# Window attention, an iterated curvature flow on images, and a convolution chain

A Trainium2 kernel in raw Bass, and a series of changes to it. Each change is traced through the code, then its result is given.

`build` runs three stages one after another through DRAM scratch: `attention_stage`, `surface_stage` and `conv_chain`. In `surface_stage` every slot s lets the PE run up to three matmul phases into two four-bank PSUM tensors, where slot s and phase p use `ps[(s + p) % 2]`; the scalar and vector engines copy, clip and combine the derivative fields in the same slot or later ones, and the gpsimd queue adds sums by accumulating DMA. `conv_chain` streams row groups through four convolutions, with rings `image` and `middle` in SBUF and two-slot buffers `hidden`, `deep` and `outs`. Each engine has its own in-order program, and counting semaphores such as `made_ac`, `copied_ac`, `taken_ac`, `out_done` and `stored` order the engines against each other.

## The inputs

The reference program's inputs, by name, type and shape:

~~~text
x: float32 [4, 16, 512, 512]
L0_conv_pos_w: float32 [16, 1, 3, 3]
L0_conv_pos_b: float32 [16]
L0_conv_alpha1: float32 [1, 1, 16]
L0_conv_beta1: float32 [1, 1, 16]
L0_conv_color1: float32 [16, 16]
L0_conv_qkv_w: float32 [48, 16]
L0_conv_qkv_b: float32 [48]
L0_conv_proj_w: float32 [16, 16]
L0_conv_proj_b: float32 [16]
L0_conv_alpha2: float32 [1, 1, 16]
L0_conv_beta2: float32 [1, 1, 16]
L0_conv_color2: float32 [16, 16]
L0_conv_fc1_w: float32 [64, 16]
L0_conv_fc1_b: float32 [64]
L0_conv_fc2_w: float32 [16, 64]
L0_conv_fc2_b: float32 [16]
L1_conv_alpha_param: float32 []
L1_conv_beta_param: float32 []
L2_conv_w1: float32 [16, 16, 3, 3]
L2_conv_b1: float32 [16]
L2_conv_w2: float32 [16, 16, 3, 3]
L2_conv_b2: float32 [16]
L3_conv_w1: float32 [16, 16, 3, 3]
L3_conv_b1: float32 [16]
L3_conv_w2: float32 [16, 16, 3, 3]
L3_conv_b2: float32 [16]
~~~

## The kernel

This version passes the check below. Parts that the changes do not touch are left out, as marked.

~~~python
from contextlib import ExitStack
import concourse.bass as bass
from concourse import mybir
F32 = mybir.dt.float32
F32R = mybir.dt.float32r
ALU = mybir.AluOpType
ACT = mybir.ActivationFunctionType
AX = mybir.AxisListType
STEPS = 10
def attention_stage(nc, x, dst, wt, DST_PAD=2):
    P = 128
    B, C, HP, WP = x.shape
    H, W = HP - 2, WP - 2
    WS = 8
    N = WS * WS
    HEADS, HD = 2, C // 2
    WR = P // C
    WC = 8
    CW = WC * WS
    T = WC * N
    RG = WR // 2
    SROWS = WR * WS
    STRIPS, PAIRS = H // SROWS, W // (2 * CW)
    BODIES = B * STRIPS * PAIRS
    CHUNKS = 2 * BODIES
    with ExitStack() as ctx:
        def sb(n, shape):
            return ctx.enter_context(nc.sbuf_tensor("att_" + n, shape, F32))
        def sem(n):
            return ctx.enter_context(nc.semaphore("att_" + n))
        def psum(n, shape):
            return ctx.enter_context(nc.psum_tensor("att_" + n, shape, F32))
# ... lines 33 to 79 left out
        STEPS_OF_CONV = 10
        TAPS = [(1, 1)] + [(dy, dx) for dy in range(3) for dx in range(3) if (dy, dx) != (1, 1)]
        def wait(eng, s, value):
            if not isinstance(value, int) or value > 0:
                eng.wait_ge(s, value)
# ... lines 85 to 93 left out
        def there(c):
            return not isinstance(c, int) or 0 <= c < CHUNKS
        def after(eng, *users):
            for s, c in users:
                if there(c):
                    eng.wait_ge(s, c + 1)
                    return
        block = ctx.enter_context(nc.Block())
        @block.sync
        def _(sp):
            for t, name in ((color, "color"), (qkv_raw, "qkv"), (fc1_raw, "fc1"), (w_proj, "proj"), (w_fc2, "fc2"),
                            (ident, "ident"), (vec, "vec"), (pick, "pick"), (minus, "minus")):
                sp.dma_start(t[:], wt[name]).then_inc(w_in, 16)
            def place(k, n):
                return k // (STRIPS * n), (k // n) % STRIPS, k % n
            def load(i, par):
                b, s, c = place(i, 2 * PAIRS)
                wait(sp, conv_step, (i - 1) * STEPS_OF_CONV)
                for w in range(WR):
                    src = x[bass.ds(b, 1), :, bass.ds(s * SROWS + w * WS, WS + 2), bass.ds(c * CW, CW + 2)]
                    sp.dma_start(xin[w * C:(w + 1) * C, par, :, :], src.rearrange("a c r w -> (a c) r w")).then_inc(x_in[par], 16)
            def store(k, half):
                b, s, c = place(k, PAIRS)
                sp.wait_ge(row_copied, (k + 1) * 2)
                for w in range(WR):
                    to = dst[bass.ds(b, 1), :, bass.ds(s * SROWS + w * WS + DST_PAD, WS), bass.ds(c * (2 * CW), 2 * CW)]
                    sp.dma_start(to.rearrange("a c r w -> (a c) r w"),
                                 out_rows[w * C:(w + 1) * C, half, :, :]).then_inc(out_stored[half], 16)
            for i in range(7):
                load(i, i % 2)
            with sp.Fori(0, (BODIES - 4) // 2) as k:
                for half in range(2):
                    load(k * 4 + half * 2 + 7, 1)
                    store(k * 2 + half, half)
                    load(k * 4 + half * 2 + 8, 0)
            load(CHUNKS - 1, 1)
            for k in range(BODIES - 4, BODIES):
                store(k, k % 2)
            for half in range(2):
                sp.wait_ge(out_stored[half], 16 * WR * (BODIES // 2))
        @block.tensor
        def _(pe):
# ... lines 136 to 147 left out
            WH = WC // 2
# ... lines 149 to 163 left out
            def turn_max(i):
                if not there(i):
                    return
                pe.wait_ge(max_done, i * 2 + 2)
                wait(pe, mx_copied, i)
                pe.transpose(ps_t[:, :], mx[:, :, :].rearrange("p g k -> p (g k)"), ident[:, :]).then_inc(mx_turned, 1)
# ... lines 170 to 224 left out
            def query(i, turn4):
                if not there(i):
                    return
                pe.wait_ge(conv_step, (i + 1) * STEPS_OF_CONV)
                after(pe, (v_split, i - 1))
                pe.matmul(ps_m[1], w_qkv[:, 0, :], xs[:, turn4, :], start=True, stop=True).then_inc(q_made, 1)
            def key(i, turn4):
                if not there(i):
                    return
                after(pe, (rec_made, i - 2), (k_split, i - 1))
                pe.matmul(ps_m[0], w_qkv[:, 1, :], xs[:, turn4, :], start=True, stop=True).then_inc(k_made, 1)
            def value(i, turn4):
                if not there(i):
# ... lines 238 to 254 left out
            def project(i):
                if not there(i):
                    return
                pe.wait_ge(o_done, i + 1)
                after(pe, (y_done, i - 1), (k_split, i + 2))
                pe.matmul(ps_m[0], w_proj[:, :], o_sb[:, :], start=True, stop=True).then_inc(proj_made, 1)
# ... lines 261 to 398 left out
            def top(i, half):
                if not there(i):
                    return
                dve.wait_ge(s_made, i * 2 + (half + 1))
                dve.tensor_reduce(mx[:, :, half * WC:(half + 1) * WC], ps_w[:, :, :].rearrange("p g (k m) -> p g k m", m=N),
                                  AX.X, ALU.max).then_inc(max_done, 1)
            def copy_max(i):
                if not there(i):
                    return
                dve.wait_ge(mx_turned, i + 1)
                wait(dve, t_made, i * 2)
                dve.tensor_copy(mx_t[:, :], ps_t[:, :]).then_inc(mx_copied, 1)
# ... lines 411 to 445 left out
def attention_weights(a):
    import numpy as np
    C, WR, HID = 16, 8, 64
    f = np.float32
    def blocks(m):
        i, o = m.shape
        z = np.zeros((WR, i, WR, o), m.dtype)
        for r in range(WR):
            z[r, :, r, :] = m
        return z.reshape(WR * i, WR * o)
    def tile(v):
        return np.tile(np.asarray(v).reshape(-1), 128 // np.asarray(v).size).reshape(128, 1)
# ... lines 458 to 462 left out
    vec = np.concatenate(
        [np.tile(a["pos_w"].reshape(C, 9), (WR, 1)), tile(a["pos_b"]), tile(a["alpha1"]), tile(a["beta1"]), tile(a["alpha2"]),
# ... lines 465 to 480 left out
def surface_consts():
    import numpy as np
    R = 64
# ... lines 484 to 490 left out
    for taps, div, weights in profiles.values():
        r = len(taps) // 2
        band = np.zeros((R, R), np.float32)
        for m in range(R):
# ... lines 495 to 499 left out
    return np.tile(np.stack(mats, axis=1).astype(np.float32), (2, 1, 1))
def surface_stage(nc, x1, u10, mats, alpha_in, beta_in, STEPS):
    P = 128
    IMAGES, HP, W = x1.shape
    HALO = 2
    H = HP - 2 * HALO
    R = 64
    OWN = R - 2 * HALO
    KT = 4
    REST = H - 2 * KT * OWN - 2 * HALO
    BLOCK = REST + 2 * HALO
    GI = 8
    HI = GI // 2
    GROUPS = IMAGES // GI
    UNITS = HI * KT + 1
    FIRST = HI // 2
    REST_UNIT = FIRST * KT
    TOTAL = GROUPS * STEPS * UNITS
    NM = mats.shape[1]
    EPS = 1e-6
    DT = 0.01
    TW = 2 * W
    UX = [(-1, 0), (1, 1)]
    UY = [(-1, 2), (0, 3), (1, 2)]
    UXX = [(-2, 4), (0, 5), (2, 4)]
    ONE = 6
    TOP = [OWN * b for b in range(KT)]
    REST_TOP = TOP[-1] + OWN
    TOP += [REST_TOP + REST + OWN * b for b in range(KT)]
    OWNED = [(0 if b == 0 else HALO, R if b == 2 * KT - 1 else R - HALO) for b in range(2 * KT)]
    LOW, HIGH = slice(0, R), slice(R, P)
    CROSSED = [(LOW, HIGH), (HIGH, LOW)]
    STRAIGHT = [(LOW, LOW), (HIGH, HIGH)]
    def unit0(j):
        return j * KT + (1 if j >= FIRST else 0)
    with ExitStack() as ctx:
        def sb(name, shape, dt=F32):
            return ctx.enter_context(nc.sbuf_tensor(name, shape, dt))
        def sem(name):
            return ctx.enter_context(nc.semaphore(name))
        u = sb("surf_u", [P, UNITS, 2, W + 4])
        matf = sb("surf_matf", [P, NM, R])
        ab = sb("surf_ab", [P, 2])
        absab = sb("surf_absab", [P, 2])
# ... lines 544 to 546 left out
        D_FIELDS = ["m", "q0", "q1", "p0", "p1", "B0", "B1", "A0", "A1", "C0", "C1"]
        R_FIELDS = ["q20", "q21", "p20", "p21", "B20", "B21", "Ha0", "Ha1", "Hc0", "Hc1", "mB0", "mB1",
                    "nK0", "nK1", "rK0", "rK1", "rH0", "rH1"]
        deriv = sb("surf_deriv", [P, len(D_FIELDS), TW + 2])
        rest = sb("surf_rest", [P, len(R_FIELDS), TW])
        ds = sb("surf_ds", [P, 2, W + 4])
        ps = [ctx.enter_context(nc.psum_tensor(f"surf_ps{i}", [P, 4, W], F32)) for i in range(2)]
        init_loaded, init_set, init_done = (sem(n) for n in ("init_loaded", "init_set", "init_done"))
        batches, moved, unit_ready, updated = sem("batches"), sem("moved"), sem("unit_ready"), sem("updated")
        made_pb, made_qn, made_ac = sem("made_pb"), sem("made_qn"), sem("made_ac")
        copied_pb, copied_q, copied_ac = sem("copied_pb"), sem("copied_q"), sem("copied_ac")
        clipped_pb, clipped_q, clipped_ac, taken_ac = sem("clipped_pb"), sem("clipped_q"), sem("clipped_ac"), sem("taken_ac")
        squared, m_done, hac_done, mbnk_done = (
            sem(n) for n in ("squared", "m_done", "hac_done", "mbnk_done"))
# ... lines 561 to 563 left out
        k_made, k_clipped, h_made, h_clipped, ds_clipped = (
            sem(n) for n in ("k_made", "k_clipped", "h_made", "h_clipped", "ds_clipped"))
        taps_begun, sums_begun = sem("taps_begun"), sem("sums_begun")
        def wait(eng, s, value):
            if not isinstance(value, int) or value > 0:
                eng.wait_ge(s, value)
        def here(unit):
            return not isinstance(unit, int) or 0 <= unit < TOTAL
        def place(name, par):
            names, t, pad = (D_FIELDS, deriv, 1) if name in "mqpABC" else (R_FIELDS, rest, 0)
            return names.index(name if name == "m" else f"{name}{par}"), t, pad
        def field(name, par=0, rows=slice(0, P), lo=0, n=TW):
            i, t, pad = place(name, par)
            return t[rows, i, pad + lo:pad + lo + n]
        def pair(a, pa, b, pb, lo=0, n=TW):
            (i, t, pad), (j, _, _) = place(a, pa), place(b, pb)
            return t[:, i:j + 1:j - i, pad + lo:pad + lo + n]
        def triple(a, b, c, par):
            (i, t, pad), (j, _, _), (k, _, _) = place(a, par), place(b, par), place(c, par)
            return t[:, i:k + 1:j - i, pad:pad + TW]
        def made_in(s, phase):
            return ps[(s + phase) % 2]
        CROSS, DIAG = 0, 1
        def by_dve(par):
            return W
        def bank(par, phase, side, t):
            return 2 * t + side if phase == 2 and by_dve(1 - par) else 2 * side + t
        def made_side(par, phase, side):
            lo = bank(par, phase, side, 0)
            assert bank(par, phase, side, 1) == lo + 1
            return made_in(par, phase)[:, lo:lo + 2, :].rearrange("p t w -> p (t w)")
        def made_both(par, phase, lo=0, n=TW):
            if n < TW:
                assert lo % W == 0 and n == W
                b = bank(par, phase, CROSS, lo // W)
                assert bank(par, phase, DIAG, lo // W) == b + 1
                return made_in(par, phase)[:, b:b + 2, :]
            return made_in(par, phase)[:, :, :].rearrange("p (s t) w -> p s (t w)", s=2)
        def flat(ap):
            return ap.rearrange("p t w -> p (t w)")
        def every_slot(slot, eng, last):
            for s in range(8):
                slot(s, s % 2)
            with eng.Fori(8, TOTAL, 2) as s:
                slot(s, 0)
                slot(s + 1, 1)
            for s in range(TOTAL, last):
                slot(s, s % 2)
        block = ctx.enter_context(nc.Block())
        @block.sync
        def _(sp):
# ... lines 615 to 618 left out
            def landed(c):
                sp.wait_ge(moved, c)
                sp.sem_inc(batches, 1)
            def load_pair(g, j):
                for t in range(2):
                    img = g * GI + (j + t * HI)
                    for b in range(2 * KT):
                        sp.dma_start(u[R * (b % 2):R * (b % 2) + R, unit0(j) + b // 2, t, 2:W + 2],
                                     x1[bass.ds(img, 1), HALO + TOP[b]:HALO + TOP[b] + R, :].rearrange("a p w -> p (a w)")).then_inc(moved, 16)
            def load_rests(g):
                for t in range(2):
                    for j in range(HI):
                        img = g * GI + (j + t * HI)
                        sp.dma_start(u[j * BLOCK:(j + 1) * BLOCK, REST_UNIT, t, 2:W + 2],
                                     x1[bass.ds(img, 1), HALO + REST_TOP:HALO + REST_TOP + BLOCK, :].rearrange("a p w -> p (a w)")).then_inc(moved, 16)
            def store_pair(g, j):
                for t in range(2):
# ... lines 636 to 646 left out
            def edge_rows(j):
                a, b = unit0(j), unit0(j) + KT - 1
                sp.dma_start(u[0:1, a], u[1:2, a]).then_inc(moved, 16)
                sp.dma_start(u[P - 1:P, b], u[P - 2:P - 1, b]).then_inc(moved, 16)
                return 2
# ... lines 652 to 679 left out
            EX = 16 * (6 * HI + 4 * HI)
            STEP_A = REST_UNIT + 1
            def exchange(done, before):
# ... lines 683 to 697 left out
                sp.sem_inc(unit_ready, UNITS - STEP_A + 1)
            def boundary(g, done, before, load):
                c = before
                for j in range(HI):
# ... lines 702 to 722 left out
            BD = 16 * (2 * (loads_pair * HI + rests) + 2 * HI)
            GROUP_MOVES = (STEPS - 1) * EX + BD
# ... lines 725 to 734 left out
        def _(pe):
            pe.wait_ge(init_loaded, 48)
            def run(par, phase, crossed, straight):
                dst = made_in(par, phase)
                (taps, k), (terms, fields) = crossed, straight
                n = max(len(taps), len(terms))
                for i in range(n):
                    for t in range(2):
                        if taps:
                            off, mat = taps[i]
                            for rows, out in CROSSED:
                                mm = pe.matmul(dst[out, bank(par, phase, CROSS, t), :], matf[rows, mat, :], u[rows, k, t, off + 2:off + 2 + W],
                                               start=(i == 0), stop=(i == n - 1))
                        if terms:
                            off, mat = terms[i]
                            for rows, out in STRAIGHT:
                                mm = pe.matmul(dst[out, bank(par, phase, DIAG, t), :], matf[rows, mat, :],
                                               field(*fields[i], rows=rows, lo=t * W + off, n=W),
                                               start=(i == 0), stop=(i == n - 1))
                return mm
            def slot(s, k, par):
                o = 1 - par
                new = not isinstance(s, int) or s < TOTAL
                old = not isinstance(s, int) or 1 <= s <= TOTAL
                total = not isinstance(s, int) or 3 <= s <= TOTAL + 2
                none = ([], None)
                q_old = [("q", o)] * 3
                if new or old:
                    if new:
                        pe.wait_ge(unit_ready, s + 1)
                    wait(pe, copied_q, s)
                    wait(pe, h_made, s - 3)
                    pe.sem_inc(taps_begun, 1)
                    run(par, 0, (UX, k) if new else none, (UX, q_old) if old else none).then_inc(made_pb, 1)
                if new or total:
                    wait(pe, copied_ac, s if new or old else TOTAL + 1)
                    wait(pe, taken_ac, s if new or old else TOTAL + 1)
                    if total:
                        wait(pe, h_made, s - 4)
                        wait(pe, mbnk_done, s - 2)
                    pe.sem_inc(taps_begun, 1)
                    run(par, 1, (UY, k) if new else none,
                        ([(0, ONE)] * 3, [("Ha", o), ("Hc", o), ("mB", o)]) if total else none).then_inc(made_qn, 1)
                if new or old:
                    wait(pe, copied_pb, s + 1)
                    pe.sem_inc(taps_begun, 1)
                    run(par, 2, (UXX, k) if new else none, (UY, q_old) if old else none).then_inc(made_ac, 1)
            for s in range(2 * UNITS):
                slot(s, s % UNITS, s % 2)
            with pe.Fori(2 * UNITS, TOTAL, 6 * UNITS) as s:
                for k in range(6 * UNITS):
                    slot(s + k, k % UNITS, k % 2)
            for s in range(TOTAL, TOTAL + 3):
                slot(s, s % UNITS, s % 2)
        @block.scalar
        def _(act):
            act.preload_act_table_set("natural_log_exp_and_others")
            def copy(par, phase, crossed, straight, lo=0):
                if crossed and straight:
                    n = TW - lo
                    return act.activation(pair(*crossed, *straight, lo, n), made_both(par, phase, lo, n), ACT.Copy)
                side, f = (CROSS, crossed) if crossed else (DIAG, straight)
                if lo:
                    return act.activation(field(*f, lo=lo, n=W), made_in(par, phase)[:, bank(par, phase, side, 1), :], ACT.Copy)
                return act.activation(field(*f), made_side(par, phase, side), ACT.Copy)
            def slot(s, par):
                o = 1 - par
                if here(s - 1) or here(s - 2):
                    act.wait_ge(made_ac, s)
                    wait(act, mbnk_done, s - 2)
                    copy(o, 2, ("A", o) if here(s - 1) else None, ("C", par) if here(s - 2) else None, by_dve(par)).then_inc(copied_ac, 1)
                if here(s - 2):
                    act.wait_ge(clipped_q, s - 1)
                    act.wait_ge(clipped_pb, s)
                    wait(act, nk_sum, (s - 3) * 16)
                    act.activation(triple("q2", "p2", "B2", par), triple("q", "p", "B", par), ACT.Square).then_inc(squared, 1)
                if here(s - 3):
                    act.wait_ge(g_sum, (s - 2) * 16)
                    wait(act, ds_clipped, s - 4)
                    act.activation(field("rH", o), field("q2", o), ACT.Ln, bias=1.0 + EPS).then_inc(g_ln, 1)
                if here(s) or here(s - 1):
                    act.wait_ge(made_pb, s + 1)
                    if here(s - 2):
                        wait(act, squared, s - 1)
                    wait(act, m_done, min(s - 1, TOTAL) if isinstance(s, int) else s - 1)
                    copy(par, 0, ("p", par) if here(s) else None, ("B", o) if here(s - 1) else None).then_inc(copied_pb, 1)
                if here(s - 3):
                    act.wait_ge(g_ln, s - 2)
                    act.activation(field("rH", o), field("rH", o), ACT.Exp, scale=1.5).then_inc(g_pow, 1)
                if here(s - 3):
                    act.wait_ge(g_pow, s - 2)
                    act.activation(field("rH", o), field("rH", o), ACT.Ln, bias=EPS, scale=2.0).then_inc(pow_ln, 1)
                    act.wait_ge(pow_ln, s - 2)
                    act.activation(field("rH", o), field("rH", o), ACT.Exp, scale=-1.0).then_inc(rh_done, 1)
                if here(s):
                    act.wait_ge(made_qn, s + 1)
                    copy(par, 1, ("q", par), None).then_inc(copied_q, 1)
                if here(s - 3):
                    act.activation(field("rK", o), field("q2", o), ACT.Square, bias=1.0).then_inc(den_squared, 1)
                    act.wait_ge(den_squared, s - 2)
                    act.activation(field("rK", o), field("rK", o), ACT.Ln, bias=EPS).then_inc(den_ln, 1)
                    act.wait_ge(den_ln, s - 2)
                    act.activation(field("rK", o), field("rK", o), ACT.Exp, scale=-1.0).then_inc(rk_done, 1)
            every_slot(slot, act, TOTAL + 3)
        @block.gpsimd
        def _(pool):
            def slot(s, par):
                if here(s - 4):
                    pool.wait_ge(k_clipped, s - 3)
                    pool.wait_ge(h_clipped, s - 3)
                    wait(pool, ds_sum, (s - 4) * 16)
                    pool.sem_inc(sums_begun, 1)
                    pool.dma_start(field("rH", par), field("rK", par), accum_op=ALU.add).then_inc(ds_sum, 16)
                if here(s - 2):
                    pool.wait_ge(squared, s - 1)
                    pool.wait_ge(hac_done, s - 1)
                    wait(pool, g_sum, (s - 2) * 16)
                    pool.sem_inc(sums_begun, 1)
                    pool.dma_start(field("q2", par), field("p2", par), accum_op=ALU.add).then_inc(g_sum, 16)
                    pool.wait_ge(mbnk_done, s - 1)
                    pool.wait_ge(squared, s - 1)
                    wait(pool, nk_sum, (s - 2) * 16)
                    pool.sem_inc(sums_begun, 1)
                    pool.dma_start(field("nK", par), field("B2", par), accum_op=ALU.add).then_inc(nk_sum, 16)
                if here(s - 4):
                    pool.wait_ge(ds_clipped, s - 3)
                    wait(pool, u_added, (s - 4) * 32)
                    k = bass.ds((s - 4) % UNITS, 1)
                    for found, rows in CROSSED:
                        pool.dma_start(u[rows, k, :, :].rearrange("p a t w -> p (a t w)"), flat(ds[found, :, :]),
                                       accum_op=ALU.add).then_inc(u_added, 16)
            every_slot(slot, pool, TOTAL + 4)
        @block.vector
        def _(dve):
            for c in (0, W + 2):
                dve.memset(u[:, :, :, c:c + 2].rearrange("p k t w -> p (k t) w"), 0.0).then_inc(init_set, 1)
                dve.memset(ds[:, :, c:c + 2], 0.0).then_inc(init_set, 1)
            dve.memset(deriv[:, :, 0:TW + 2:TW + 1], 0.0).then_inc(init_set, 1)
            dve.wait_ge(init_set, 5)
            dve.sem_inc(init_done, 1)
            dve.wait_ge(init_loaded, 48)
            dve.scalar_tensor_tensor(out=absab[:, :], in0=ab[:, :], scalar=-1.0, in1=ab[:, :], op0=ALU.mult, op1=ALU.max).then_inc(init_set, 1)
# ... lines 877 to 882 left out
            CLIP = (10.0, -10.0, ALU.min, ALU.max)
            def clip_fields(first, second, lo=0, n=TW):
                both = pair(*first, *second, lo, n) if first and second else field(*(first or second), lo=lo, n=n)
                return dve.tensor_scalar(both, both, *CLIP)
            def take(first, second, par, phase):
                if first and second:
                    return dve.tensor_scalar(pair(*first, *second, 0, W), made_both(par, phase, 0, W), *CLIP)
                side = CROSS if first else DIAG
                return dve.tensor_scalar(field(*(first or second), n=W), made_in(par, phase)[:, bank(par, phase, side, 0), :], *CLIP)
            def clip_to(f, which):
                return dve.tensor_scalar(f, f, clips[:, which, 0:1], clips[:, which, 1:2], ALU.min, ALU.max)
            def slot(s, par):
                o = 1 - par
                if here(s - 2):
                    dve.wait_ge(made_ac, s)
                    dve.tensor_scalar(field("q", par), field("q", par), *CLIP).then_inc(clipped_q, 1)
                if here(s - 1) or here(s - 2):
                    ac = ("A", o) if here(s - 1) else None, ("C", par) if here(s - 2) else None
                    if by_dve(par):
                        dve.wait_ge(made_ac, s)
                        wait(dve, mbnk_done, s - 2)
                        take(*ac, o, 2).then_inc(taken_ac, 1)
                if here(s - 2):
                    dve.wait_ge(clipped_q, s - 1)
                    dve.wait_ge(clipped_pb, s - 1)
                    dve.scalar_tensor_tensor(out=field("m"), in0=field("q", par), scalar=2.0, in1=field("p", par),
                                             op0=ALU.mult, op1=ALU.mult).then_inc(m_done, 1)
                if here(s - 1) or here(s - 2):
                    dve.wait_ge(copied_ac, s)
                    clip_fields(*ac, by_dve(par), TW - by_dve(par)).then_inc(clipped_ac, 1)
                if here(s - 4):
                    dve.wait_ge(rk_done, s - 3)
                    dve.wait_ge(nk_sum, (s - 3) * 16)
                    dve.scalar_tensor_tensor(out=field("rK", par), in0=field("nK", par), scalar=minus_alpha, in1=field("rK", par),
                                             op0=ALU.mult, op1=ALU.mult).then_inc(k_made, 1)
                    dve.wait_ge(k_made, s - 3)
                    clip_to(field("rK", par), 0).then_inc(k_clipped, 1)
                if here(s - 2):
                    dve.wait_ge(squared, s - 1)
                    dve.wait_ge(clipped_ac, s)
                    dve.wait_ge(taken_ac, s)
                    dve.scalar_tensor_tensor(out=pair("Ha", par, "Hc", par), in0=pair("q2", par, "p2", par), scalar=1.0,
                                             in1=pair("A", par, "C", par), op0=ALU.add, op1=ALU.mult).then_inc(hac_done, 1)
                    dve.wait_ge(m_done, s - 1)
# ... lines 927 to 929 left out
                if here(s - 5):
                    dve.wait_ge(u_added, (s - 4) * 32)
                    uv = u[:, bass.ds((s - 5) % UNITS, 1), :, 2:W + 2].rearrange("p a t w -> p (a t) w")
                    dve.tensor_scalar(uv[:, :, 0:W:W - 1], uv[:, :, 1:W - 1:W - 3], 1.0, None, ALU.mult).then_inc(updated, 1)
                if here(s) or here(s - 1):
                    dve.wait_ge(copied_pb, s + 1)
                    clip_fields(("p", par) if here(s) else None, ("B", o) if here(s - 1) else None).then_inc(clipped_pb, 1)
# ... lines 937 to 943 left out
                if here(s - 4):
                    dve.wait_ge(ds_sum, (s - 3) * 16)
                    dve.tensor_scalar(ds[:, :, 2:W + 2], field("rH", par).rearrange("p (t w) -> p t w", t=2), DT, -DT,
                                      ALU.min, ALU.max).then_inc(ds_clipped, 1)
            every_slot(slot, dve, TOTAL + 5)
PAIRS_A_GROUP = 4
TAPS_X = 3
def conv_chain(nc, src, mix_with, dst, weights, bias, edge):
    P = 128
    Q = 32
    B, C, HP, W = src.shape
    PAD = (HP - dst.shape[2]) // 2
    G4 = PAIRS_A_GROUP
    GROUPS = dst.shape[2] // (2 * G4)
    LAST = GROUPS
    RING = 4 * G4
    LOADS = 16 * 2 * B
    with ExitStack() as ctx:
        def sb(n, shape):
            return ctx.enter_context(nc.sbuf_tensor("chain_" + n, shape, F32))
        def sem(n):
            return ctx.enter_context(nc.semaphore("chain_" + n))
        w_sb = sb("w", [P, 4, 2, TAPS_X, Q])
        b_sb = sb("b", [P, 4])
        e_sb = sb("e", [P, 6])
        us = sb("us", [P, 4, G4, W])
        xs = sb("xs", [P, 4, G4, W])
        image = sb("image", [P, RING, W + 2])
        hidden = sb("hidden", [P, 2, B, W + 2])
        middle = sb("middle", [P, RING, W + 2])
        deep = sb("deep", [P, 2, B, W + 2])
        outs = sb("outs", [P, 2, G4, W])
        ps = [ctx.enter_context(nc.psum_tensor(f"chain_ps{k}", [P, 4, W], F32)) for k in range(2)]
        w_in, padded = sem("w_in"), sem("padded")
        loaded = [sem(f"loaded{k}") for k in range(4)]
        scaled, mix_done = sem("scaled"), sem("mix_done")
        taps_begun = sem("taps_begun")
        c1_made, c2_begun, c2_made = sem("c1_made"), sem("c2_begun"), sem("c2_made")
        c3_made, c4_begun, c4_made = sem("c3_made"), sem("c4_begun"), sem("c4_made")
        hidden_done, middle_done, deep_done, out_done = (
            sem(n) for n in ("hidden_done", "middle_done", "deep_done", "out_done"))
        stored = [sem(f"stored{k}") for k in range(2)]
        def wait(eng, s, value):
            if not isinstance(value, int) or value > 0:
                eng.wait_ge(s, value)
        def there(m):
            return not isinstance(m, int) or 0 <= m <= LAST
        def first(m):
            return isinstance(m, int) and m == 0
        def final(m):
            return isinstance(m, int) and m == LAST
        def every_cycle(eng, cycle):
            for t in range(-1, 4):
                cycle(t, t % 4)
            with eng.Fori(4, LAST - 7, 4) as t:
                for k in range(4):
                    cycle(t + k, k)
            for t in range(LAST - 4, LAST + 3):
                cycle(t, t % 4)
        def outs_of(m):
            return range(1, G4) if first(m) else range(1) if final(m) else range(G4)
        block = ctx.enter_context(nc.Block())
        @block.sync
        def _(sp):
            sp.dma_start(w_sb[:], weights).then_inc(w_in, 16)
            sp.dma_start(b_sb[:, :], bias).then_inc(w_in, 16)
            sp.dma_start(e_sb[:, :], edge).then_inc(w_in, 16)
            def load(t, r):
                if isinstance(t, int) and not 0 <= t < GROUPS:
                    return
                wait(sp, mix_done, t - 3)
                for to, of in ((us, src), (xs, mix_with)):
                    for b in range(B):
                        for s in range(2):
                            rows = of[b, :, bass.ds(t * (2 * G4) + (PAD + s), 2 * G4 - 1), :]
                            sp.dma_start(to[Q * b + C * s:Q * b + C * s + C, r], rows[:, 0:2 * G4 - 1:2, :]).then_inc(loaded[r], 16)
            for t in range(3):
                load(t, t)
            every_cycle(sp, lambda t, r: load(t + 4, r))
        @block.tensor
        def _(pe):
            pe.wait_ge(w_in, 48)
            pe.wait_ge(padded, 4)
            def across(m, conv, to, ring, shift, made):
                pe.sem_inc(taps_begun, 1)
                for half in range(2):
                    for dx in range(TAPS_X):
                        for q in range(1 if final(m) else G4):
                            if (first(m) and q == 0 and half == 0) or (final(m) and half == 1):
                                continue
                            lone = (first(m) and q == 0) or final(m)
                            for b in range(B):
                                mm = pe.matmul(to[Q * q:Q * q + Q, b, :], w_sb[Q * b:Q * b + Q, conv, half, dx, :],
                                               ring[Q * b:Q * b + Q, (q + half - 1 + shift) % RING, dx:dx + W],
                                               start=(dx == 0 and (half == 0 or lone)), stop=(dx == TAPS_X - 1 and (half == 1 or lone)))
                mm.then_inc(made, 1)
            def along(m, par, conv, to, rows, half, made):
                pe.sem_inc(taps_begun, 1)
                for dx in range(TAPS_X):
                    for i in outs_of(m):
                        q, p = (i, par) if half else ((i - 1) % G4, par if i else 1 - par)
                        for b in range(B):
                            mm = pe.matmul(to[Q * b:Q * b + Q, i, :], w_sb[Q * q:Q * q + Q, conv, half, dx, :],
                                           rows[Q * q:Q * q + Q, p, b, dx:dx + W],
                                           start=(half == 0 and dx == 0), stop=(half == 1 and dx == TAPS_X - 1))
                mm.then_inc(made, 1)
            def conv1(m, r):
                if not there(m):
                    return
                pe.wait_ge(mix_done, GROUPS if final(m) else m + 1)
                wait(pe, middle_done, m)
                across(m, 0, ps[0], image, G4 * r, c1_made)
            def conv2(m, r, half):
# ... lines 1057 to 1061 left out
                else:
                    pe.wait_ge(c2_begun, m + 1)
                    along(m, r % 2, 1, ps[0], hidden, 1, c2_made)
            def conv3(m, r):
                if not there(m):
                    return
                pe.wait_ge(middle_done, LAST + 1 if final(m) else m + 2)
                wait(pe, out_done, m)
                across(m, 2, ps[1], middle, G4 * r + 1, c3_made)
            def conv4(m, r, half):
# ... lines 1072 to 1076 left out
                else:
                    pe.wait_ge(c4_begun, m + 1)
                    along(m, r % 2, 3, ps[1], deep, 1, c4_made)
            def cycle(t, r):
                conv2(t, r, 0)
                conv3(t - 2, (r - 2) % 4)
                conv2(t, r, 1)
                conv4(t - 2, (r - 2) % 4, 0)
                conv1(t + 1, (r + 1) % 4)
                conv4(t - 2, (r - 2) % 4, 1)
            every_cycle(pe, cycle)
        @block.scalar
        def _(act):
            act.wait_ge(w_in, 48)
            act.wait_ge(padded, 4)
            def relu(m, par, conv, of, to):
                if first(m) or final(m):
                    e, n = (3 * (conv // 2) + (0 if first(m) else 1), P if first(m) else Q)
                    mask = 2 if first(m) else 5
                    return act.activation(to[0:n, par, :, 1:W + 1], of[0:n, :, :], ACT.Relu,
                                          bias=e_sb[0:n, e:e + 1], scale=e_sb[0:n, mask:mask + 1])
                return act.activation(to[:, par, :, 1:W + 1], of[:, :, :], ACT.Relu, bias=b_sb[:, conv:conv + 1])
            def hide(m, r):
                if not there(m):
                    return
                act.wait_ge(c1_made, m + 1)
                relu(m, r % 2, 0, ps[0], hidden).then_inc(hidden_done, 1)
            def deepen(m, r):
                if not there(m):
                    return
                act.wait_ge(c3_made, m + 1)
                relu(m, r % 2, 2, ps[1], deep).then_inc(deep_done, 1)
            def store(m, r):
                if not there(m):
                    return
                act.wait_ge(out_done, m + 1)
                n, k = len(outs_of(m)), outs_of(m)[0]
                for b in range(B):
                    for s in range(2):
                        rows = dst[b, :, bass.ds(m * (2 * G4) + (2 * k - 2 + s), 2 * n - 1), :]
                        act.dma_start(rows[:, 0:2 * n - 1:2, :],
                                      outs[Q * b + C * s:Q * b + C * s + C, r % 2, k:k + n]).then_inc(stored[r % 2], 16)
            def cycle(t, r):
                store(t - 3, (r - 3) % 4)
                deepen(t - 2, (r - 2) % 4)
                hide(t + 1, (r + 1) % 4)
            every_cycle(act, cycle)
            store(LAST, LAST % 4)
            for k in range(2):
                act.wait_ge(stored[k], LOADS * ((LAST - k) // 2 + 1))
        @block.vector
        def _(dve):
            for a in (image, middle):
                dve.memset(a[:, :, 0:W + 2:W + 1], 0.0).then_inc(padded, 1)
            for a in (hidden, deep):
                dve.memset(a[:, :, :, 0:W + 2:W + 1].rearrange("p k b w -> p (k b) w"), 0.0).then_inc(padded, 1)
            dve.wait_ge(padded, 4)
            dve.wait_ge(w_in, 48)
            def mix(t, r):
                if isinstance(t, int) and not 0 <= t < GROUPS:
                    return
                dve.wait_ge(loaded[r], (t + (4 - r)) * (LOADS // 2))
                dve.tensor_scalar(xs[:, r], xs[:, r], 0.3, None, ALU.mult).then_inc(scaled, 1)
                dve.wait_ge(scaled, t + 1)
                wait(dve, c1_made, t - 2)
                dve.scalar_tensor_tensor(out=image[:, G4 * r:G4 * r + G4, 1:W + 1], in0=us[:, r], scalar=0.7, in1=xs[:, r],
                                         op0=ALU.mult, op1=ALU.add).then_inc(mix_done, 1)
            def add_image(m, r):
                if not there(m):
                    return
                dve.wait_ge(c2_made, m + 1)
                dve.wait_ge(mix_done, GROUPS if final(m) else m + 1)
                lo, hi = outs_of(m)[0], outs_of(m)[-1] + 1
                cuts = [lo, 1, hi] if r == 0 and lo == 0 and hi > 1 else [lo, hi]
                for a, b in zip(cuts, cuts[1:]):
                    s = (G4 * r + a - 1) % RING
                    last = dve.scalar_tensor_tensor(out=middle[:, G4 * r + a:G4 * r + b, 1:W + 1], in0=ps[0][:, a:b, :],
                                                    scalar=b_sb[:, 1:2], in1=image[:, s:s + b - a, 1:W + 1], op0=ALU.add, op1=ALU.add)
                last.then_inc(middle_done, 1)
            def add_middle(m, r):
                if not there(m):
                    return
                dve.wait_ge(c4_made, m + 1)
                dve.wait_ge(middle_done, m + 1)
                wait(dve, stored[r % 2], (m - r % 2) * (LOADS // 2))
                a, b = outs_of(m)[0], outs_of(m)[-1] + 1
                dve.scalar_tensor_tensor(out=outs[:, r % 2, a:b, :], in0=ps[1][:, a:b, :], scalar=b_sb[:, 3:4],
                                         in1=middle[:, G4 * r + a:G4 * r + b, 1:W + 1], op0=ALU.add, op1=ALU.add).then_inc(out_done, 1)
            mix(0, 0)
            def cycle(t, r):
                add_middle(t - 3, (r - 3) % 4)
                mix(t + 2, (r + 2) % 4)
                add_image(t, r)
            every_cycle(dve, cycle)
            add_middle(LAST, LAST % 4)
def chain_weights(ws):
    import numpy as np
    C = ws[0].shape[0]
# ... lines 1175 to 1182 left out
    return np.tile(m.reshape(2 * C, len(ws), 2, TAPS_X, 2 * C), (4, 1, 1, 1, 1))
def chain_biases(bs):
    import numpy as np
    return np.stack([np.tile(b, 8) for b in bs], axis=1)
def chain_edges(bs):
# ... lines 1188 to 1192 left out
    for b, own in ((bs[0], top), (bs[2], bottom)):
        cols += [np.where(top, np.tile(b, 8), 0), np.where(bottom, np.tile(b, 8), 0), np.where(own, one, 0)]
    return np.stack(cols, axis=1).astype(bs[0].dtype)
def build(nc, ins, out):
    B, C, H, W = out.shape
    def scratch(name):
        return nc.dram_tensor(name, (B, C, H + 4, W), F32, kind="Internal").ap()
    attended, flowed = (scratch(n) for n in ("attended", "flowed"))
    attention_stage(nc, ins["x"], attended, {n[4:]: ins[n] for n in ins if n.startswith("att_")})
    def images(a):
        return a.rearrange("b c h w -> (b c) h w")
    surface_stage(nc, images(attended), images(flowed), ins["surf_mats"], ins["alpha"], ins["beta"], STEPS)
    conv_chain(nc, flowed, attended, out, ins["chain_w"], ins["chain_b"], ins["chain_edge"])
def kernel(**inputs):
# ... lines 1207 to 1224 left out
    ins = {n: nc.dram_tensor("in_" + n, a.shape, F32, kind="ExternalInput").ap() for n, a in arrays.items()}
    out = nc.dram_tensor("out_0", given["x"].shape, F32, kind="ExternalOutput").ap()
# ... lines 1227 to 1230 left out
~~~

## The check

Each version is built for the chip and then run in the instruction-level simulator with its race detector on. The run must end, and the outputs must be finite and agree with the reference within bounds. A version can fail by a data race (a PSUM bank conflict among them), a semaphore race, a deadlock, NaN or inf, wrong values, a read of memory that it has not written, or a refusal by the build. The simulator fills memory that was never written with NaN and refuses most reads of bytes that still belong to an earlier tile.

## Change 1, to the kernel above

~~~diff
--- before.py
+++ after.py
@@ -585,7 +585,7 @@
             return ps[(s + phase) % 2]
         CROSS, DIAG = 0, 1
         def by_dve(par):
-            return W
+            return W if par == 0 else 0
         def bank(par, phase, side, t):
             return 2 * t + side if phase == 2 and by_dve(1 - par) else 2 * side + t
         def made_side(par, phase, side):
@@ -768,7 +768,8 @@
                     run(par, 0, (UX, k) if new else none, (UX, q_old) if old else none).then_inc(made_pb, 1)
                 if new or total:
                     wait(pe, copied_ac, s if new or old else TOTAL + 1)
-                    wait(pe, taken_ac, s if new or old else TOTAL + 1)
+                    if by_dve(par):
+                        wait(pe, taken_ac, s if new or old else TOTAL + 1)
                     if total:
                         wait(pe, h_made, s - 4)
                         wait(pe, mbnk_done, s - 2)
@@ -902,6 +903,8 @@
                         dve.wait_ge(made_ac, s)
                         wait(dve, mbnk_done, s - 2)
                         take(*ac, o, 2).then_inc(taken_ac, 1)
+                    else:
+                        dve.sem_inc(taken_ac, 1)
                 if here(s - 2):
                     dve.wait_ge(clipped_q, s - 1)
                     dve.wait_ge(clipped_pb, s - 1)
~~~

The change makes `by_dve(par)` return `W` in even slots and 0 in odd ones, where the PE skips its wait on `taken_ac` and the vector engine raises it with `sem_inc`. Two things are to be checked: whether `bank`, `copy` and `clip_fields` agree on the phase 2 layout for each parity, and whether `copied_ac` and `taken_ac` order every phase 2 read before phase 1 overwrites it.

For phase 2 `bank` tests `by_dve(1 - par)` in the writing slot; the readers run one slot later and test `by_dve(par)`, the same number. An odd slot's matmuls use `2 * t + side`: in the next even slot `take` reads banks 0 and 1, `copy` with `lo` = `W` reads 2 and 3, and `clip_fields` starts at `W`. An even slot's matmuls use `2 * side + t`: in the next odd slot `lo` is 0, `copy` reads all four banks side by side, and `clip_fields` covers `TW` columns. The layouts agree.

Phase 1 of slot s overwrites `ps[(s + 1) % 2]`, filled by phase 2 of slot s - 1. In odd s only `copy` reads it, and the PE waits for `copied_ac` >= s. In even s from 2 to `TOTAL`, `take` reads too, and the PE waits for `taken_ac` >= s.

The vector engine raises `taken_ac` once in each slot from 1 to `TOTAL + 1`. Its own `dve.wait_ge(taken_ac, s)` keeps it in slot s until that take has ended, so a later `sem_inc` never stands in for an unfinished take.

Verdict: it passes the check.

Result: the version passed the check.

## Change 2, on top of change 1

~~~diff
--- before.py
+++ after.py
@@ -768,8 +768,7 @@
                     run(par, 0, (UX, k) if new else none, (UX, q_old) if old else none).then_inc(made_pb, 1)
                 if new or total:
                     wait(pe, copied_ac, s if new or old else TOTAL + 1)
-                    if by_dve(par):
-                        wait(pe, taken_ac, s if new or old else TOTAL + 1)
+                    wait(pe, taken_ac, s if new or old else TOTAL + 1)
                     if total:
                         wait(pe, h_made, s - 4)
                         wait(pe, mbnk_done, s - 2)
~~~

The change makes the PE wait for `taken_ac` before phase 1 in every slot, where it had waited only in slots with a nonzero `by_dve(par)`. Two things are to be checked: whether `taken_ac` reaches the awaited count in every slot, `TOTAL + 1` in the tail included, and whether the odd-slot `dve.sem_inc(taken_ac, 1)` is reached without needing matmuls that this wait holds back.

Vector-engine slots 1 to `TOTAL + 1` meet `here(s - 1) or here(s - 2)`. Each adds one to `taken_ac`, by `take` in even slots and by `dve.sem_inc(taken_ac, 1)` in odd ones, so slot s brings it to s. PE slots up to `TOTAL` wait for s, where the helper drops the value 0, and slots `TOTAL + 1` and `TOTAL + 2` wait for `TOTAL + 1`. Every awaited count is reached. An odd raise cannot overtake the take before it, because `dve.wait_ge(taken_ac, s)` in the even slot blocks until that take ends.

In odd slot s, from 3 on, the `sem_inc` is preceded by `dve.wait_ge(made_ac, s)` and the clip of `q`. Phase 2 of PE slot s - 1 raises `made_ac` to s, and the PE issues it before any matmul of slot s. Slot s - 1 of the vector engine awaits `copied_pb` >= s, which rests on phase 0 of PE slot s - 1, and, where that unit exists, a `ds_sum` of the older unit s - 5. The held matmuls start at phase 1 of slot s, so these waits close no circle.

Verdict: it passes the check.

Result: the version passed the check.

## Change 3, on top of change 1

~~~diff
--- before.py
+++ after.py
@@ -585,7 +585,7 @@
             return ps[(s + phase) % 2]
         CROSS, DIAG = 0, 1
         def by_dve(par):
-            return W if par == 0 else 0
+            return W
         def bank(par, phase, side, t):
             return 2 * t + side if phase == 2 and by_dve(1 - par) else 2 * side + t
         def made_side(par, phase, side):
~~~

The change makes `by_dve` return `W` for both parities, so that in odd slots too `take` handles half of the phase 2 columns and `copy` the other half. Two things are to be checked: whether `bank` places phase 2 output in odd and even slots where `take` and `copy` read it, and whether `taken_ac` rises once per slot, upon the end of that slot's `take`.

With `by_dve` constant, `bank` gives `2 * t + side` in phase 2 for both parities: the columns of t = 0 go to banks 0 and 1, those of t = 1 to banks 2 and 3. `take` asks `made_both` for lo = 0 and reads 0 and 1; `copy` has `lo` = `W` and n = `W` and reads 2 and 3, so both asserts hold. In slot 1 only `A` exists, in banks 0 and 2; in slot `TOTAL + 1` only `C`, in 1 and 3, and the one-sided branches pick exactly those. The PSUM page of the Trainium skill makes two engines on one bank and quadrant at once an error; these two reads share no bank.

`if by_dve(par):` now holds in each vector-engine slot from 1 to `TOTAL + 1`, so each issues one `take` with `.then_inc(taken_ac, 1)` and the `else` emits nothing. The same test now makes the PE wait for `taken_ac` >= s in odd slots too, ahead of the phase 1 that overwrites `ps[(s + 1) % 2]`. The `TOTAL + 1` raises equal the tail's awaited count.

Verdict: it passes the check.

Result: the version passed the check.

## Change 4, to the kernel above

~~~diff
--- before.py
+++ after.py
@@ -977,7 +977,7 @@
         w_in, padded = sem("w_in"), sem("padded")
         loaded = [sem(f"loaded{k}") for k in range(4)]
         scaled, mix_done = sem("scaled"), sem("mix_done")
-        taps_begun = sem("taps_begun")
+        taps_begun, paced = sem("taps_begun"), sem("paced")
         c1_made, c2_begun, c2_made = sem("c1_made"), sem("c2_begun"), sem("c2_made")
         c3_made, c4_begun, c4_made = sem("c3_made"), sem("c4_begun"), sem("c4_made")
         hidden_done, middle_done, deep_done, out_done = (
@@ -1008,18 +1008,52 @@
             sp.dma_start(w_sb[:], weights).then_inc(w_in, 16)
             sp.dma_start(b_sb[:, :], bias).then_inc(w_in, 16)
             sp.dma_start(e_sb[:, :], edge).then_inc(w_in, 16)
-            def load(t, r):
+            def load(t, r, quarter):
                 if isinstance(t, int) and not 0 <= t < GROUPS:
                     return
-                wait(sp, mix_done, t - 3)
-                for to, of in ((us, src), (xs, mix_with)):
-                    for b in range(B):
-                        for s in range(2):
-                            rows = of[b, :, bass.ds(t * (2 * G4) + (PAD + s), 2 * G4 - 1), :]
-                            sp.dma_start(to[Q * b + C * s:Q * b + C * s + C, r], rows[:, 0:2 * G4 - 1:2, :]).then_inc(loaded[r], 16)
+                if quarter == 0:
+                    wait(sp, mix_done, t - 3)
+                    sp.sem_inc(paced, 1)
+                to, of = ((us, src), (xs, mix_with))[quarter // 2]
+                for b in range(B // 2 * (quarter % 2), B // 2 * (quarter % 2 + 1)):
+                    for s in range(2):
+                        rows = of[b, :, bass.ds(t * (2 * G4) + (PAD + s), 2 * G4 - 1), :]
+                        sp.dma_start(to[Q * b + C * s:Q * b + C * s + C, r], rows[:, 0:2 * G4 - 1:2, :]).then_inc(loaded[r], 16)
+            def store(m, r):
+                if not there(m):
+                    return
+                sp.wait_ge(out_done, m + 1)
+                sp.sem_inc(paced, 1)
+                n, k = len(outs_of(m)), outs_of(m)[0]
+                for b in range(B):
+                    for s in range(2):
+                        rows = dst[b, :, bass.ds(m * (2 * G4) + (2 * k - 2 + s), 2 * n - 1), :]
+                        sp.dma_start(rows[:, 0:2 * n - 1:2, :],
+                                     outs[Q * b + C * s:Q * b + C * s + C, r % 2, k:k + n]).then_inc(stored[r % 2], 16)
+            def behind(made, m):
+                if there(m):
+                    sp.wait_ge(made, m + 1)
+                    sp.sem_inc(paced, 1)
+            def cycle(t, r):
+                behind(c2_begun, t)
+                load(t + 4, r, 0)
+                behind(c3_made, t - 2)
+                store(t - 3, (r - 3) % 4)
+                behind(c2_made, t)
+                load(t + 4, r, 1)
+                behind(c4_begun, t - 2)
+                load(t + 4, r, 2)
+                behind(c1_made, t + 1)
+                load(t + 4, r, 3)
             for t in range(3):
-                load(t, t)
-            every_cycle(sp, lambda t, r: load(t + 4, r))
+                for quarter in range(4):
+                    load(t, t, quarter)
+                if t == 0:
+                    sp.wait_ge(loaded[0], 2 * LOADS)
+            every_cycle(sp, cycle)
+            store(LAST, LAST % 4)
+            for k in range(2):
+                sp.wait_ge(stored[k], LOADS * ((LAST - k) // 2 + 1))
         @block.tensor
         def _(pe):
             pe.wait_ge(w_in, 48)
~~~

The change splits each `load` in `conv_chain` into quarters paced behind PE semaphores, and adds a `store` of `outs` with closing waits on `stored` to the sync engine. Two things are to be checked: whether the new `behind` waits form no cycle with `mix_done` and `loaded`, and whether `stored[r % 2]` counts, over all queues that store, what `add_middle` needs before it rewrites `outs`.

In sync-engine cycle t the `behind` waits name `conv2(t)`, `conv3(t - 2)`, `conv4(t - 2)` and `conv1(t + 1)`, while the quarters load group t + 4. `conv1(t + 1)` needs `mix(t + 1)`, whose group was loaded in cycle t - 3 or before the first cycle. Four quarters of B DMAs add 64 * B to `loaded[r]`, the `2 * LOADS` that `mix(0, 0)` awaits. No circle arises here.

The scalar engine's `store` stands outside the diff, and its `cycle` still calls it. In cycle 3 both engines wait for `out_done` >= 1 and issue m = 0: n = 3, k = 1, 2 * B DMAs each, from slot 0 of `outs` to the same rows of `dst`. Neither awaits the other's `stored[0]`. The Trainium skill's DMA page says that only a waited completion semaphore orders DMAs of different queues, so the two writes of `dst` race. Their bytes are equal, so this pair alone would not harm a chip.

A second fault comes later, at m = 2: `stored[0]` collects `2 * LOADS` for m = 0, but `add_middle` awaits `LOADS` and can rewrite `outs` under unfinished stores.

Verdict: it fails with a data race.

Result: the version failed with a data race.

~~~text
RaceCondition: Single-core race (core 0)
WRITE(out_0) without proper synchronization with prior op WRITE(out_0) that updates chain_stored0 to 16, but this WRITE only waited on chain_stored0 >= 0. Both are SDMA packets (numbered per (queue, engine) ring, over the whole run, in the order their producers registered them): prior is packets on HWDGE queue of Activation (qActDynamicHW) engines 0,1,2,3,4,5,6,7,8,9,10,11,12,13,14,15 (#0 on engine 0); current is packets on HWDGE queue of SP (qSPDynamicHW) engines 0,1,2,3,4,5,6,7,8,9,10,11,12,13,14,15 (#7299 on engine 0): different DMA queues, and nothing but a waited semaphore orders packets  [cut]
[cut]
~~~
